# A change to a kernel

A Trainium2 kernel in raw Bass. Each change is traced through the code before it is run; then its result is given, and at the end why.

## The inputs

From the reference program:

~~~python
kernel_name = 'mk_seq_postln_d1_jaxref_r4_6ea376'
~~~

The reference program's inputs, by name, type and shape:

~~~text
L0_attn_x: float32 [1, 4096, 256]
L0_attn_Wqkv_w: float32 [256, 256]
L0_attn_Wqkv_b: float32 [256]
L0_attn_U: float32 [16, 32]
L0_attn_Wo_w: float32 [256, 256]
L0_ffn_w1_w: float32 [1024, 256]
L0_ffn_w1_s: float32 [1024]
L0_ffn_w2_w: float32 [1024, 256]
L0_ffn_w2_s: float32 [1024]
L0_ffn_h1_w: float32 [1024, 1024]
L0_ffn_h1_s: float32 [1024]
L0_ffn_h2_w: float32 [1024, 1024]
L0_ffn_h2_s: float32 [1024]
L0_ffn_w3_w: float32 [256, 1024]
L0_ffn_w3_s: float32 [256]
~~~

## The kernel

This version passes the check below. Parts that the changes do not touch are left out, as marked.

~~~python
from contextlib import ExitStack
import numpy as np
import concourse.bass as bass
from concourse import mybir
F32, F32R, BF16, I32 = mybir.dt.float32, mybir.dt.float32r, mybir.dt.bfloat16, mybir.dt.int32
ALU = mybir.AluOpType
ACT = mybir.ActivationFunctionType
AX = mybir.AxisListType
P = 128
N, D, H = 4096, 256, 16
DK = D // H
HALF = DK // 2
NT = N // P
QW = 512
NQ = N // QW
TQ = QW // P
HT = NT // H
KT = N // P
DC = D // P
HID = 1024
HC = HID // P
VW = 32
BL = 4
NBLK = H // BL
KQ = 8
KEYS = KQ * P
QPB = KT // KQ
PAIRS = 2 * KT
NB_ALL = NQ * NBLK
SLOTS = 3
RING = 6
ROUND = 1.5 * 2.0 ** 23
EPS = 1e-5
YS = 2
XB, FB = 3, 4
WCHUNKS = (2 * DC * HID + 2 * HC * HID + HC * D) // QW
SUM_LOW, SUM_HIGH = 1e-26, 1e37
class Steps:
    def __init__(self, eng, sem, base=0):
        self.eng, self.sem, self.base, self.n = eng, sem, base, 0
    def did(self, ins):
        ins.then_inc(self.sem, 1)
        self.n += 1
    def settle(self):
        self.eng.wait_ge(self.sem, self.base + self.n)
def postln_block(nc, a, out):
    ctx = ExitStack()
    with ctx:
        def sb(name, shape, dt):
            return ctx.enter_context(nc.sbuf_tensor(name, shape, dt))
        def sem(name):
            return ctx.enter_context(nc.semaphore(name))
        KSD = nc.dram_tensor("KSD", (H, 2 * DK, N), F32).ap()
        QSD = nc.dram_tensor("QSD", (H, 2 * DK + 2, N), F32).ap()
        ident = sb("ident", [P, P], F32)
        identb = sb("identb", [P, P], BF16)
        sgn = sb("sgn", [P, 2, DC, D], BF16)
        alpha = sb("alpha", [P, 2, D], F32)
        s3 = sb("s3", [P, D], F32)
        s12 = sb("s12", [P, 4, HC], F32)
        mx = sb("mx", [P, 2, 3, TQ], F32)
        ma = sb("ma", [P, 3, TQ], F32)
        qTb = sb("qTb", [P, TQ * DC, P], BF16)
        sm = sb("sm", [P, 8, H], F32)
        st = sb("st", [P, 2, TQ, 6], F32)
        mv = sb("mv", [P, 2, TQ, 2], F32)
        rs = sb("rs", [P, 2, 2, TQ], F32)
        yq = sb("yq", [P, TQ, D], F32)
        same = sb("same", [P, QW], F32)
        flag = sb("flag", [1, 2], I32)
        epsc = sb("epsc", [P, 1], F32)
        def scope(*shapes):
            with ExitStack() as life:
                return [life.enter_context(nc.sbuf_tensor(*shape)) for shape in shapes]
        def weight_tiles(life, exact):
            dt, tag = (F32R, "r") if exact else (F32, "f")
            return [life.enter_context(nc.sbuf_tensor(name + tag, shape, dt)) for name, shape in (
                ("w12", [P, 2, DC, HID]), ("wh1", [P, HC, HID]), ("wh2", [P, HC, HID]), ("w3", [P, HC, D]))]
        def mlp_memory(exact, weights):
            dt, tag, parts = (F32R, "r", 2) if exact else (F32, "f", 1)
            xb, yb, qb2, SL, hf, a, b, x1 = scope(
                ("xb" + tag, [P, XB * TQ, D], F32),
                ("yb" + tag, [P, TQ * D], F32),
                ("qb2" + tag, [P, TQ, D], BF16),
                ("SL" + tag, [P, 2, QW], F32),
                ("hf" + tag, [P, FB, QW], F32),
                ("hidden_a" + tag, [P, parts, HC, QW], dt),
                ("hidden_b" + tag, [P, parts, HC, QW], dt), ("x1T" + tag, [P, parts, DC, QW], dt))
            w12, h1, h2, w3 = weights
            return xb, yb, qb2, SL, hf, w12, [h1, h2], w3, [a, b], x1
        mlp = {}
        with ExitStack() as life:
            weights = weight_tiles(life, True)
            PB, KSL, QSL, V17, accS, Y, LS, rl = scope(
                ("PB", [P, RING, 2 * QW], F32),
                ("KSL", [P, 2, 2, KEYS], F32R),
                ("QSL", [P, 2, 2, QW], F32R),
                ("V17", [P, NT, H, DK + 1], F32),
                ("accS", [P, QW], F32),
                ("Y", [P, YS, H, DK], F32),
                ("LS", [P, NB_ALL, H], F32),
                ("rl", [P, H], F32))
            mlp[True] = mlp_memory(True, weights)
            MK, MQ, mrow = scope(("MK", [P, N], F32R), ("MQ", [P, N], F32R), ("mrow", [P, 2, P], F32R))
        with ExitStack() as life:
            mlp[False] = mlp_memory(False, weight_tiles(life, False))
        TD, TP, xg, xq, qb, rq, rk, rkT, sqq, sqk, qhl, khl, sqn, shr, rotq, rotk, bias, UTt, gblk, ones, nbk, kmp = scope(
            ("TD", [P, 4 * QW], F32), ("TP", [P, 4 * QW], F32),
            ("xg", [P, 2, TQ, D], F32), ("xq", [P, TQ, D], F32), ("qb", [P, TQ, D], BF16),
            ("rq", [P, TQ, H, DK], F32), ("rk", [P, TQ, H, DK], F32), ("rkT", [P, 2, QW], F32),
            ("sqq", [P, 2, QW], F32R), ("sqk", [P, 2, QW], F32R),
            ("qhl", [P, 2, 2, QW], F32R), ("khl", [P, 2, 2, QW], F32R),
            ("sqn", [H, N], F32), ("shr", [H, 2, QW], F32R),
            ("rotq", [P, 2, NT, HALF], F32), ("rotk", [P, 2, HT * H * HALF], F32), ("bias", [P, D], F32),
            ("UTt", [2 * DK, P], F32), ("gblk", [P, P], F32), ("ones", [P, P], F32),
            ("nbk", [P, 2, H], F32R), ("kmp", [H, 4 * H], F32))
        PS = ctx.enter_context(nc.psum_tensor("PS", [P, 8, QW], F32))
        ACC, MISC = PS[:, 6, :], PS[:, 7, :]
        MISCB = MISC.bitcast(BF16).rearrange("p (a b) -> p a b", b=P)
        W = TD[:, 0:1024].rearrange("p (w c d) -> p w c d", w=2, d=D)
        WA = TD[:, 1024:2048].rearrange("p (w c d) -> p w c d", w=2, d=D)
        WB = TP[:, 0:1024].rearrange("p (w c d) -> p w c d", w=2, d=D)
        WSG = TP[:, 1024:1536].bitcast(BF16).rearrange("p (w c d) -> p w c d", w=2, d=D)
        wc = [yq[:, :, :].rearrange("p i d -> p (i d)")[:, k * QW:(k + 1) * QW] for k in range(2)]
        wc16 = [qTb[:, 4 * k:4 * k + 4, :].rearrange("p a b -> p (a b)") for k in range(2)]
        consts_in, weights_in, x_in = sem("consts_in"), sem("weights_in"), [sem(f"x_in{k}") for k in range(2)]
        dve_set, pe_set = sem("dve_set"), sem("pe_set")
        dve_p, dve_c = sem("dve_p"), sem("dve_c")
        x_used, q_ready, qT_ready, qT_saved, proj_ready = (sem("x_used"), sem("q_ready"), sem("qT_ready"),
                                                           sem("qT_saved"), sem("proj_ready"))
        proj_saved, rq_ready, rk_ready, pool_rot = sem("proj_saved"), sem("rq_ready"), sem("rk_ready"), sem("pool_rot")
        rqT_ready, rkT_ready, rkT_saved, kg_ready = sem("rqT_ready"), sem("rkT_ready"), sem("rkT_saved"), sem("kg_ready")
        q_high, k_high, q_split, k_split = sem("q_high"), sem("k_high"), sem("q_split"), sem("k_split")
        qn_ready, qn_saved, kn_ready, kn_saved = sem("qn_ready"), sem("qn_saved"), sem("kn_ready"), sem("kn_saved")
        q_out, k_out = sem("q_out"), sem("k_out")
        kmax_T, kmax_ok, kmax_rt, shift_ok, shift_out = (sem("kmax_T"), sem("kmax_ok"), sem("kmax_rt"), sem("shift_ok"),
                                                         [sem(f"shift_out{k}") for k in range(2)])
        slots_set, setup_done = sem("slots_set"), sem("setup_done")
        attended = sem("attended")
        y_back, x_back = sem("y_back"), sem("x_back")
        w_in = {e: [sem(f"w_in{k}_{e}") for k in range(4)] for e in (True, False)}
        wc_in, pool_step, weights_checked = [sem(f"wc_in{k}") for k in range(2)], sem("pool_step"), sem("weights_checked")
        stored = sem("stored")
        def attempt(tag, rows):
            at = {name: sem(f"{name}_{tag}") for name in (
                "scores_ready", "probs_ready", "probs_free", "acc_saved", "y_ready", "dve_step")}
            for name in ("k_in", "q_in", "y_out"):
                at[name] = [sem(f"{name}{k}_{tag}") for k in range(2)]
            at["rows"] = rows
            return at
        def wait_alone(eng, *waits):
            waits = [(sem, value if isinstance(value, int) else eng.to_reg(value)) for sem, value in waits]
            eng.wait_ge(consts_in, 16)
            for sem, value in waits:
                eng.wait_ge(sem, value)
        first, again = attempt("first", 3 * DK + 1), attempt("again", 3 * DK + 2)
        sums_checked, sums_T, flag_ready = sem("sums_checked"), sem("sums_T"), sem("flag_ready")
        m_in, m_done = sem("m_in"), sem("m_done")
        half_ready = [sem(f"half_ready{k}") for k in range(2)]
        half_used = [sem(f"half_used{k}") for k in range(2)]
        negmax_ready, negmaxT_ready, mrow_high, mrow_ready, mrow_out = (
            sem("negmax_ready"), sem("negmaxT_ready"), sem("mrow_high"), sem("mrow_ready"), sem("mrow_out"))
        final_ready = sem("final_ready")
        y_ready, yT_ready, yT_saved, o_ready = sem("y_ready"), sem("yT_ready"), sem("yT_saved"), sem("o_ready")
        var_ready, std_ready, x1_ready = sem("var_ready"), sem("std_ready"), sem("x1_ready")
        x1T_ready, x1T_saved = sem("x1T_ready"), sem("x1T_saved")
        l_ready = [sem(f"layer{k + 1}_ready") for k in range(4)]
        l_saved = [sem(f"layer{k + 1}_saved") for k in range(4)]
        l_read = [sem(f"layer{k + 1}_read") for k in range(3)]
        silu_saved, x1_split, dve_f = sem("silu_saved"), sem("x1_split"), sem("dve_f")
        proj_bank = PS[:, 0:2, :].rearrange("p a (b d) -> p (a b) d", d=D)
        oproj_bank = PS[:, 5:7, :].rearrange("p a (b d) -> p (a b) d", d=D)
        x1T_bank = PS[:, 5:7, :].rearrange("p a (b t) -> p (a b) t", t=P)
        out_bank = PS[:, 4:4 + TQ, 0:D]
        def maxima(v, s, m):
            s.did(v.tensor_scalar(m[:, 0, :], m[:, 0, :], 1e-6, None, ALU.max))
            s.settle()
            s.did(v.reciprocal(m[:, 1, :], m[:, 0, :]))
            s.did(v.tensor_scalar(m[:, 2, :], m[:, 0, :], 1.0 / 7.0, None, ALU.mult))
            s.settle()
        block = ctx.enter_context(nc.Block())
        K_DVE_F = {True: 50, False: 25}
        def scores_pe(pe, at, n0, pair):
            unit, s = divmod(pair, 2)
            b, kt = divmod(unit, KT)
            q, k = divmod(b * KT + kt, KQ)
            if s == 0 and k == 0:
                pe.wait_ge(at["k_in"][q % 2], n0 * (QPB * 32) + (q // 2 + 1) * 64)
            if s == 0 and kt == 0:
                pe.wait_ge(at["q_in"][b % 2], n0 * 32 + (b // 2 + 1) * 64)
            for e in range(2):
                r = slice(64 * e, 64 * e + at["rows"])
                ins = pe.matmul(PS[:, 2 * (pair % SLOTS) + e, :], KSL[r, q % 2, s, k * P:(k + 1) * P],
                                QSL[r, b % 2, s, :], start=True, stop=True, tile_position=(64 * e, 0))
            ins.then_inc(at["scores_ready"], 1)
        def sums_pe(pe, at, unit, hb):
            kt = unit % KT
            c, u = divmod(kt, HT)
            for i in range(BL):
                h = hb * BL + i
                ins = pe.matmul(ACC[i * VW:i * VW + DK + 1, :], V17[:, HT * h + u, c, :],
                                PB[:, (2 * unit + i // 2) % RING, (i % 2) * QW:(i % 2 + 1) * QW],
                                start=kt == 0, stop=kt == KT - 1, tile_position=(0, i * VW))
            ins.then_inc(at["probs_free"], 1)
        def attend_pe(pe, at, n0, blocks, one):
            units = blocks * KT
            for pair in range(SLOTS):
                scores_pe(pe, at, n0, pair)
            for unit in range(units):
                pe.wait_ge(at["probs_ready"], n0 * PAIRS + (2 * unit + 2 + one))
                for pair in (2 * unit + 3, 2 * unit + 4):
                    if pair < 2 * units:
                        scores_pe(pe, at, n0, pair)
                b = unit // KT
                if unit % KT == 0:
                    pe.wait_ge(at["acc_saved"], n0 + (b + 1 + one))
                sums_pe(pe, at, unit, b % NBLK)
        def attend_act(act, at, n0, blocks, one):
            for pair in range(2 * blocks * KT):
                act.wait_ge(at["scores_ready"], n0 * PAIRS + (pair + 1 + one))
                if pair >= RING or one:
                    act.wait_ge(at["probs_free"], n0 * KT + (max(0, (pair - RING) // 2 + 1) + one))
                slot = 2 * (pair % SLOTS)
                act.activation(PB[:, pair % RING, :], PS[:, slot:slot + 2, :].rearrange("p a b -> p (a b)"),
                               ACT.Exp).then_inc(at["probs_ready"], 1)
        def attend_dve(v, at, n0, blocks, one):
            sums = accS[:, :].rearrange("p (b f) -> p b f", f=VW)
            for b in range(blocks):
                s = Steps(v, at["dve_step"], n0 * 2 + (2 * b + 2 * one))
                v.wait_ge(at["probs_free"], n0 * KT + (b * KT + KT + one))
                if b > 0 or one:
                    v.wait_ge(at["y_ready"], n0 + (b + one))
                v.transpose(accS[:, :], ACC).then_inc(at["acc_saved"], 1)
                v.wait_ge(at["acc_saved"], n0 + (b + 2 + one))
                s.did(v.reciprocal(rl[:, :], sums[:, :, DK]))
                s.did(v.tensor_copy(LS[:, bass.ds(n0 + b, 1), :].rearrange("p a i -> p (a i)"), sums[:, :, DK]))
                s.settle()
# ... lines 238 to 242 left out
        def load_keys(sp, at, q):
            hb, k = divmod(q % (NBLK * QPB), QPB)
            ks = KSD.rearrange("(s e) r k -> e r s k", e=2)
            for e in range(2):
                for r0, r1, to in ((0, 2 * DK, 0), (0, DK, 2 * DK)):
                    sp.dma_start(KSL[64 * e + to:64 * e + to + r1 - r0, q % 2, :, :].bitcast(F32),
                                 ks[e, r0:r1, 2 * hb:2 * hb + 2, k * KEYS:(k + 1) * KEYS]).then_inc(at["k_in"][q % 2], 16)
        def load_queries(sp, at, b, j):
            hb = b % NBLK
            qs = QSD.rearrange("(s e) r k -> e r s k", e=2)
            for e in range(2):
                for r0, r1, to in ((0, DK, 0), (0, at["rows"] - DK, DK)):
                    sp.dma_start(QSL[64 * e + to:64 * e + to + r1 - r0, b % 2, :, :].bitcast(F32),
                                 qs[e, r0:r1, 2 * hb:2 * hb + 2, bass.ds(j * QW, QW)]).then_inc(at["q_in"][b % 2], 16)
        def attend_sp(sp, at, n0, j0, blocks, one):
            def spill(b):
                sp_wait(at["y_ready"], n0 + (b + 1 + one))
                row = y_rows[bass.ds(n0 + b, 1)].rearrange("a p c -> (a p) c") if one else y_rows[b]
                sp.dma_start(row, Y[:, b % YS, :, :].rearrange("p h f -> p (h f)")).then_inc(at["y_out"][b % YS], 16)
            def sp_wait(semaphore, value):
                if one:
                    wait_alone(sp, (semaphore, value))
                else:
                    sp.wait_ge(semaphore, value)
            if one:
                sp_wait(at["scores_ready"], n0 * PAIRS + one)
            load_queries(sp, at, 0, j0)
            for q in range(blocks * QPB):
                if q >= 2:
                    sp_wait(at["scores_ready"], n0 * PAIRS + ((q - 1) * 2 * KQ + one))
                load_keys(sp, at, q)
                b = q // QPB
                if q % QPB == 1:
                    if b > 0:
                        spill(b - 1)
                    if b + 1 < blocks:
                        load_queries(sp, at, b + 1, j0 + (b + 1) // NBLK)
            spill(blocks - 1)
# ... lines 281 to 283 left out
        def maxima_sp(sp):
            with sp.Fori(0, H) as h:
                wait_alone(sp, (m_done, h + 1))
                ks = KSD[bass.ds(h, 1)].rearrange("a r k -> (a r) k")
                qs = QSD[bass.ds(h, 1)].rearrange("a r k -> (a r) k")
                sp.dma_start(MK[0:2 * DK, :].bitcast(F32), ks[0:2 * DK, :]).then_inc(m_in, 16)
                sp.dma_start(MK[2 * DK:3 * DK, :].bitcast(F32), ks[0:DK, :]).then_inc(m_in, 16)
                sp.dma_start(MQ[0:DK, :].bitcast(F32), qs[0:DK, :]).then_inc(m_in, 16)
                sp.dma_start(MQ[DK:3 * DK, :].bitcast(F32), qs[0:2 * DK, :]).then_inc(m_in, 16)
                wait_alone(sp, (mrow_ready, h + 2))
                for r in range(2):
                    sp.dma_start(qs[2 * DK + r:2 * DK + r + 1, :].rearrange("a (t p) -> (a t) p", p=P),
                                 mrow[0:NT, r, :].bitcast(F32)).then_inc(mrow_out, 16)
                wait_alone(sp, (mrow_out, h * 32 + 33))
# ... lines 298 to 332 left out
        def sums_left_range(eng):
            eng.wait_ge(flag_ready, 1)
            return eng.value_load(flag[0:1, 0:1], min_val=0, max_val=1) == 1
        def feed(eng, program):
            eng.wait_ge(flag_ready, 1)
            inexact = eng.value_load(flag[0:1, 1:2], min_val=0, max_val=1)
            with eng.If(inexact == 0):
                program(eng, True)
            with eng.If(inexact == 1):
                program(eng, False)
        def load_weights(pool, exact):
            w12, wh, w3 = mlp[exact][5:8]
            n12, nh = 2 * DC * HID, HC * HID
            for w, dst, at, n in ((0, w12[:, :, :, :].rearrange("p w c n -> p (w c n)"), 0, n12),
                                  (1, wh[0][:, :, :].rearrange("p c n -> p (c n)"), n12, nh),
                                  (2, wh[1][:, :, :].rearrange("p c n -> p (c n)"), n12 + nh, nh),
                                  (3, w3[:, :, :].rearrange("p c n -> p (c n)"), n12 + 2 * nh, HC * D)):
                pool.dma_start(dst, a["mlp"][:, at:at + n]).then_inc(w_in[exact][w], 16)
        def feed_pool(pool, exact):
            if not exact:
                for k in range(4):
                    pool.wait_ge(w_in[True][k], 16)
                load_weights(pool, False)
            for k in range(4):
                pool.wait_ge(w_in[exact][k], 16)
# ... lines 358 to 363 left out
            def load_y(g):
                for s in range(4):
                    sp.dma_start(yb[s * VW:(s + 1) * VW, :].rearrange("p (h f) -> p h f", h=H),
                                 y_v[g, s]).then_inc(y_back, 16)
            def load_x(g):
                k = g % XB * TQ
                for s in range(4):
                    sp.dma_start(xb[s * VW:(s + 1) * VW, k:k + TQ, :], x_v[g, s]).then_inc(x_back, 16)
# ... lines 372 to 390 left out
        def feed_pe(pe, exact):
            _, _, qb2, _, _, w12, wh, w3, hidden, x1p = mlp[exact]
            NP = 2 if exact else 1
            read = l_read if exact else l_saved
            x1_in = x1_split if exact else x1T_saved
            def part_y(g):
                pe.wait_ge(y_ready, g + 1)
                for i in range(TQ):
                    for c in range(DC):
                        ins = pe.transpose(MISCB[:, i * DC + c, :], qb2[:, i, c * P:(c + 1) * P], identb[:, :])
                ins.then_inc(yT_ready, 1)
            def part_o(g):
                pe.wait_ge(yT_saved, g + 1)
                for i in range(TQ):
                    for c in range(DC):
                        ins = pe.matmul(oproj_bank[:, i, :], qTb[:, i * DC + c, :], sgn[:, 1, c, :],
                                        start=c == 0, stop=c == DC - 1)
                ins.then_inc(o_ready, 1)
            def part_x1(g):
                pe.wait_ge(x1_ready, g + 1)
                for i in range(TQ):
                    for c in range(DC):
                        ins = pe.transpose(x1T_bank[:, c * TQ + i, :], yq[:, i, c * P:(c + 1) * P], ident[:, :])
                ins.then_inc(x1T_ready, 1)
            def layer1(g):
                pe.wait_ge(x1_in, g + 1)
                for o in range(HC):
                    if o >= 2:
                        pe.wait_ge(read[0], g * HC + o - 1)
                    for w in range(2):
                        for c in range(DC):
                            for r in range(NP):
                                ins = pe.matmul(PS[:, 2 * (o % 2) + w, :], w12[:, w, c, o * P:(o + 1) * P],
                                                x1p[:, r, c, :], start=c + r == 0, stop=c == DC - 1 and r == NP - 1)
                    ins.then_inc(l_ready[0], 1)
# ... lines 426 to 442 left out
            def layer4(g):
                for c in range(HC):
                    pe.wait_ge(l_saved[2], g * HC + c + 1)
                    for i in range(TQ):
                        for r in range(NP):
                            ins = pe.matmul(out_bank[:, i, :], hidden[0][:, r, c, i * P:(i + 1) * P],
                                            w3[:, c, :],
                                            start=c + r == 0, stop=c == HC - 1 and r == NP - 1)
                ins.then_inc(l_ready[3], 1)
            def body(g, more, first):
                def next_y():
                    if not first:
                        pe.wait_ge(l_saved[3], g)
                    part_y(g + 1)
# ... lines 457 to 467 left out
            part_y(0)
            part_o(0)
            part_x1(0)
            pe.wait_ge(w_in[exact][0], 16)
            body(0, True, True)
            with pe.Fori(1, NQ - 1) as g:
                body(g, True, False)
            body(NQ - 1, False, False)
        def feed_act(act, exact):
            _, _, _, SL, hf, _, _, _, hidden, x1p = mlp[exact]
            x1_whole = SL[:, :, :] if exact else x1p[:, 0, :, :]
            def sqrt(call, slots):
                act.wait_ge(var_ready, call)
                act.activation(rs[:, 0, slots[0]:slots[-1] + 1, :], mv[:, slots[0]:slots[-1] + 1, :, 1], ACT.Sqrt,
                               bias=epsc[:, :]).then_inc(std_ready, 1)
            def part_o(g):
                act.wait_ge(yT_ready, g + 1)
                act.copy(qTb[:, :, :], MISCB[:, 0:8, :]).then_inc(yT_saved, 1)
            def part_x1(g):
                act.wait_ge(x1T_ready, g + 1)
                act.copy(x1_whole.rearrange("p c n -> p (c n)"),
                         x1T_bank.rearrange("p a t -> p (a t)")).then_inc(x1T_saved, 1)
            def body(g, more, first):
                for o in range(HC):
                    act.wait_ge(l_ready[0], g * HC + o + 1)
                    if o >= 2:
                        act.wait_ge((l_read if exact else l_saved)[0], g * HC + o - 1)
                    act.activation(SL[:, o % 2, :], PS[:, 2 * (o % 2), :], ACT.Silu,
                                   scale=s12[:, 0, o:o + 1]).then_inc(silu_saved, 1)
                for l in (1, 2):
                    for o in range(HC):
                        act.wait_ge(l_ready[l], g * HC + o + 1)
                        if exact:
                            act.wait_ge(l_saved[l] if o >= FB else l_saved[l - 1], g * HC + (o - FB) % HC + 1)
                        act.activation(hf[:, o % FB, :] if exact else hidden[l % 2][:, 0, o, :], PS[:, o % 4, :], ACT.Gelu,
                                       scale=s12[:, 1 + l, o:o + 1]).then_inc((l_read if exact else l_saved)[l], 1)
                        if more and (l, o) == (1, 4):
                            part_o(g + 1)
                        if more and (l, o) == (2, 5):
                            part_x1(g + 1)
                    if l == 1:
                        sqrt(g + 2, [0] * more + [1] * (not first))
            part_o(0)
            sqrt(1, [0])
            part_x1(0)
            body(0, True, True)
            with act.Fori(1, NQ - 1) as g:
                body(g, True, False)
            body(NQ - 1, False, False)
            sqrt(NQ + 2, [1])
        def feed_dve(v, exact):
            xb, yb, qb2, SL, hf, _, _, _, hidden, x1p = mlp[exact]
            def split(sf, whole, parts, ready):
                sf.did(v.tensor_copy(parts[0], whole))
                sf.settle()
                v.tensor_tensor(parts[1], whole, parts[0], ALU.subtract).then_inc(ready, 1)
            def split_x1(sf, g):
                v.wait_ge(x1T_saved, g + 1)
                split(sf, SL[:, :, :], [x1p[:, r, :, :] for r in range(2)], x1_split)
            def split_hidden(sf, g, l):
                for o in range(HC):
                    v.wait_ge(l_read[l], g * HC + o + 1)
                    split(sf, hf[:, o % FB, :], [hidden[l % 2][:, r, o, :] for r in range(2)], l_saved[l])
            def part_y(sf, g):
                yv = yb[:, :].rearrange("p (h i f) -> p i h f", h=H, i=TQ)
                v.wait_ge(y_back, g * 64 + 64)
                sf.did(v.tensor_reduce(ma[:, 0, :], yv, AX.XY, ALU.max, apply_absolute_value=True))
                sf.settle()
                maxima(v, sf, ma)
                for i in range(TQ):
                    sf.did(v.tensor_scalar(yq[:, i, :].rearrange("p (h f) -> p h f", f=DK), yv[:, i, :, :],
                                           ma[:, 1, i:i + 1], 7.0, ALU.mult, ALU.mult))
                sf.settle()
                v.tensor_scalar(qb2[:, :, :], yq[:, :, :], ROUND, -ROUND, ALU.add, ALU.add).then_inc(y_ready, 1)
            def norms(sf, call, x1_of, out_of):
                at = lambda g: xb[:, bass.ds(g % XB * TQ, TQ), :]
                todo = []
                if x1_of is not None:
                    v.wait_ge(o_ready, x1_of + 1)
                    for i in range(TQ):
                        sf.did(v.scalar_tensor_tensor(yq[:, i, :], oproj_bank[:, i, :], ma[:, 2, i:i + 1],
                                                      alpha[:, 1, :], ALU.mult, ALU.mult))
                    sf.settle()
                    v.wait_ge(x_back, x1_of * 64 + 64)
                    sf.did(v.tensor_tensor(yq[:, :, :], yq[:, :, :], at(x1_of), ALU.add))
                    todo.append((0, yq, x1_ready))
                if out_of is not None:
                    todo.append((1, at(out_of), final_ready))
                wait_alone(v, (sf.sem, sf.base + sf.n))
                for k, src, _ in todo:
                    for i in range(TQ):
                        sf.did(v.bn_stats(st[:, k, i, :], src[:, i, :]))
                wait_alone(v, (sf.sem, sf.base + sf.n))
                for k, _, _ in todo:
                    for i in range(TQ):
                        ins = v.bn_aggr(mv[:, k, i, :], st[:, k, i, :])
                ins.then_inc(var_ready, 1)
                v.wait_ge(std_ready, call)
                for k, _, _ in todo:
                    sf.did(v.reciprocal(rs[:, 1, k, :], rs[:, 0, k, :]))
                sf.settle()
                for k, src, ready in todo:
                    for i in range(TQ):
                        ins = v.tensor_scalar(src[:, i, :], src[:, i, :], mv[:, k, i, 0:1], rs[:, 1, k, i:i + 1],
                                              ALU.subtract, ALU.mult)
                    ins.then_inc(ready, 1)
                if x1_of is not None:
                    wait_alone(v, (x1_ready, x1_of + 1))
                    sf.did(v.tensor_copy(at(x1_of), yq[:, :, :]))
            def gate(sf, g):
                for o in range(HC):
                    v.wait_ge(silu_saved, g * HC + o + 1)
                    v.scalar_tensor_tensor(hf[:, o % FB, :] if exact else hidden[0][:, 0, o, :], PS[:, 2 * (o % 2) + 1, :], s12[:, 1, o:o + 1],
                                           SL[:, o % 2, :], ALU.mult, ALU.mult).then_inc((l_read if exact else l_saved)[0], 1)
                    if exact:
                        v.wait_ge(l_read[0], g * HC + o + 1)
                        split(sf, hf[:, o % FB, :], [hidden[0][:, r, o, :] for r in range(2)], l_saved[0])
            def residual(sf, g):
                xg = xb[:, bass.ds(g % XB * TQ, TQ), :]
                v.wait_ge(l_ready[3], g + 1)
                v.tensor_tensor(yq[:, :, :], out_bank, s3[:, :].unsqueeze(1).to_broadcast([P, TQ, D]),
                                ALU.mult).then_inc(l_saved[3], 1)
                v.wait_ge(l_saved[3], g + 1)
                sf.did(v.tensor_tensor(xg, yq[:, :, :], xg, ALU.add))
            def body(g, more, first, base):
                sf = Steps(v, dve_f, base)
                gate(sf, g)
                if more:
                    v.wait_ge(x1T_saved, g + 1)
                    part_y(sf, g + 1)
                if exact:
                    split_hidden(sf, g, 1)
                norms(sf, g + 2, g + 1 if more else None, None if first else g - 1)
                if exact:
                    split_hidden(sf, g, 2)
                    if more:
                        split_x1(sf, g + 1)
                if more:
                    v.wait_ge(x1T_saved, g + 2)
                sf.settle()
                residual(sf, g)
                return sf.n
            sf = Steps(v, dve_f)
            part_y(sf, 0)
            norms(sf, 1, 0, None)
            if exact:
                split_x1(sf, 0)
            n = sf.n
            n += body(0, True, True, n)
            K = K_DVE_F[exact]
            with v.Fori(1, NQ - 1) as g:
                k = body(g, True, False, (g - 1) * K + n)
                assert k == K, k
            n += (NQ - 2) * K
            n += body(NQ - 1, False, False, n)
            norms(Steps(v, dve_f, n), NQ + 2, None, NQ - 1)
        def keys_of(x):
            return x.rearrange("p i c f -> p (i c) f").rearrange("p (h k) f -> p h k f", h=TQ // HT)
        @block.sync
        def _(sp):
            for dst, src in ((ident[:, :], a["ident"]), (gblk[:, :], a["mask"]), (UTt[:, :], a["UT"]),
                             (rotq[:, :, :, :], a["rotq"]), (rotk[:, :, :], a["rotk"]), (bias[:, :], a["bias"]),
                             (s3[:, :], a["s3"]), (s12[:, :, :], a["s12"])):
                sp.dma_start(dst, src).then_inc(consts_in, 16)
            for k, w in enumerate(("Wqkv", "Wo")):
                sp.dma_start(W[:, k, :, :], a[w].rearrange("(c p) d -> p c d", p=P)).then_inc(weights_in, 16)
            x_v = a["x"].rearrange("(t p) d -> p t d", p=P)
            def load_x(g):
                sp.dma_start(xg[:, g % 2, :, :], x_v[:, g * TQ:(g + 1) * TQ, :]).then_inc(x_in[g % 2], 16)
            load_x(0)
            load_x(1)
            for g in range(NQ):
                if g + 2 < NQ:
                    sp.wait_ge(x_used, g + 1)
                    load_x(g + 2)
                sp.wait_ge(q_split, g + 1)
                for p in range(2):
                    for half in range(2):
                        sp.dma_start(QSD[8 * half:8 * half + 8, p * DK:(p + 1) * DK, g * QW:(g + 1) * QW],
                                     qhl[:, p, half, :].bitcast(F32)).then_inc(q_out, 16)
                sp.wait_ge(k_split, g + 1)
                for p in range(2):
                    for half in range(2):
                        for u in range(2):
                            sp.dma_start(KSD[2 * g + u, p * DK:(p + 1) * DK, half * (N // 2):(half + 1) * (N // 2)].rearrange(
                                "f (c k) -> c f k", c=8), khl[:, p, half, u * 256:(u + 1) * 256].bitcast(F32)).then_inc(k_out, 16)
            for g in range(NQ):
                sp.wait_ge(shift_ok, g + 1)
                sp.dma_start(QSD[:, 2 * DK:2 * DK + 1, g * QW:(g + 1) * QW].rearrange("h a k -> (h a) k"),
                             shr[:, g % 2, :].bitcast(F32)).then_inc(shift_out[g % 2], 16)
            sp.wait_ge(q_out, 64 * NQ)
            sp.wait_ge(k_out, 128 * NQ)
            for k in range(2):
                sp.wait_ge(shift_out[k], 16 * (NQ // 2))
            sp.wait_ge(slots_set, 2)
            attend_sp(sp, first, 0, 0, NB_ALL, 0)
            with sp.If(sums_left_range(sp)):
                for k in range(2):
                    sp.wait_ge(first["y_out"][k], 16 * (NB_ALL // 2))
                maxima_sp(sp)
                with sp.Fori(0, NQ) as j:
                    attend_sp(sp, again, j * NBLK, j, NBLK, 1)
                for k in range(2):
                    sp.wait_ge(again["y_out"][k], 16 * (NB_ALL // 2) + 1)
            for k in range(2):
                sp.wait_ge(first["y_out"][k], 16 * (NB_ALL // 2))
            sp.wait_ge(attended, 1)
            feed(sp, feed_sp)
        @block.gpsimd
        def _(pool):
            t = [TP[:, k * QW:(k + 1) * QW].rearrange("p (h k f) -> p h k f", h=TQ // HT, f=HALF) for k in range(4)]
            cos, sin = (rotk[:, k, :].rearrange("p (k f) -> p k f", f=HALF).unsqueeze(1).to_broadcast(
                [P, TQ // HT, HT * H, HALF]) for k in range(2))
            rkv = keys_of(rk[:, :, :, :])
            for g in range(NQ):
                src = keys_of(V17[:, g * TQ:(g + 1) * TQ, :, 0:DK])
                even, odd = src[:, :, :, 0:DK:2], src[:, :, :, 1:DK:2]
                pool.wait_ge(proj_saved, g + 1)
                if g:
                    pool.wait_ge(rk_ready, 2 * g)
                pool.tensor_tensor(t[0], even, cos, ALU.mult).then_inc(pool_rot, 1)
                pool.tensor_tensor(t[1], odd, sin, ALU.mult).then_inc(pool_rot, 1)
                pool.tensor_tensor(t[2], even, sin, ALU.mult).then_inc(pool_rot, 1)
                pool.tensor_tensor(t[3], odd, cos, ALU.mult).then_inc(pool_rot, 1)
                pool.wait_ge(pool_rot, g * 4 + 4)
                if g:
                    pool.wait_ge(rkT_ready, g)
                pool.tensor_tensor(rkv[:, :, :, 0:HALF], t[0], t[1], ALU.subtract).then_inc(rk_ready, 1)
                pool.tensor_tensor(rkv[:, :, :, HALF:DK], t[2], t[3], ALU.add).then_inc(rk_ready, 1)
            pool.memset(same[:, :], 1.0).then_inc(pool_step, 1)
            pool.wait_ge(setup_done, 1)
            pool.wait_ge(q_out, 64 * NQ)
            pool.wait_ge(k_out, 128 * NQ)
            for k in range(2):
                pool.wait_ge(shift_out[k], 16 * (NQ // 2))
            load_weights(pool, True)
            chunk = lambda i, k: a["mlp"][:, bass.ds((2 * i + k) * QW, QW)]
            def check(i, k):
                n = i * 8 + (4 * k + 1)
                wait_alone(pool, (wc_in[k], i * 16 + 16), (pool_step, n))
                pool.tensor_copy(wc16[k], wc[k]).then_inc(pool_step, 1)
                pool.wait_ge(pool_step, n + 1)
                pool.tensor_tensor(wc[k], wc[k], wc16[k], ALU.subtract).then_inc(pool_step, 1)
                wait_alone(pool, (pool_step, n + 2))
                pool.tensor_scalar(wc[k], wc[k], 0.0, None, ALU.is_equal).then_inc(pool_step, 1)
                pool.wait_ge(pool_step, n + 3)
                pool.tensor_tensor(same[:, :], same[:, :], wc[k], ALU.mult).then_inc(pool_step, 1)
                wait_alone(pool, (pool_step, n + 4))
            for k in range(2):
                pool.dma_start(wc[k], chunk(0, k)).then_inc(wc_in[k], 16)
            with pool.Fori(0, WCHUNKS // 2 - 1) as i:
                for k in range(2):
                    check(i, k)
                    pool.dma_start(wc[k], chunk(i + 1, k)).then_inc(wc_in[k], 16)
            for k in range(2):
                check(WCHUNKS // 2 - 1, k)
            pool.nop().then_inc(weights_checked, 1)
            pool.wait_ge(attended, 1)
            feed(pool, feed_pool)
        @block.tensor
        def _(pe):
            pe.wait_ge(consts_in, 16 * 8)
            pe.wait_ge(dve_set, 3)
            ins = pe.matmul(PS[:, 0, 0:2 * DC], ones[:, :], sm[:, 0, 0:2 * DC], start=True, stop=True)
            ins.then_inc(pe_set, 1)
            pe.wait_ge(dve_set, 7)
            for k in range(2):
                for c in range(DC):
                    ins = pe.matmul(PS[:, 1 + k, c * P:(c + 1) * P], ones[:, :], accS[:, (k * DC + c) * P:(k * DC + c + 1) * P],
                                    start=True, stop=True)
            ins.then_inc(pe_set, 1)
            pe.matmul(PS[:, 3, 0:P], UTt[:, :], UTt[:, :], start=True, stop=True).then_inc(pe_set, 1)
            pe.wait_ge(dve_set, 8)
            for k in range(2):
                for c in range(DC):
                    for r in range(DC):
                        ins = pe.transpose(MISCB[:, k * 4 + c * 2 + r, :], WSG[:, k, r, c * P:(c + 1) * P], identb[:, :])
            ins.then_inc(pe_set, 1)
            pe.wait_ge(dve_set, 13)
            def turn_x(g):
                pe.wait_ge(q_ready, g + 1)
                for i in range(TQ):
                    for c in range(DC):
                        ins = pe.transpose(MISCB[:, i * DC + c, :], qb[:, i, c * P:(c + 1) * P], identb[:, :])
                ins.then_inc(qT_ready, 1)
            def project(g):
                pe.wait_ge(qT_saved, g + 1)
                for i in range(TQ):
                    for c in range(DC):
                        ins = pe.matmul(proj_bank[:, i, :], qTb[:, i * DC + c, :], sgn[:, 0, c, :],
                                        start=c == 0, stop=c == DC - 1)
                ins.then_inc(proj_ready, 1)
            def turn(bank, src, ready):
                for half in range(2):
                    for i in range(TQ):
                        ins = pe.transpose(PS[:, bank + half, i * P:(i + 1) * P],
                                           src[:, i, 8 * half:8 * half + 8, :].rearrange("p a f -> p (a f)"), ident[:, :])
                ins.then_inc(ready, 1)
            def norms(src, ready):
                for half in range(2):
                    ins = pe.matmul(PS[0:H, 6, :], nbk[:, half, :], src[:, half, :], start=half == 0, stop=half == 1)
                ins.then_inc(ready, 1)
            turn_x(0)
            project(0)
            for g in range(NQ):
                pe.wait_ge(rq_ready, 2 * g + 2)
                if g:
                    pe.wait_ge(q_split, g)
                turn(2, rq, rqT_ready)
                pe.wait_ge(rk_ready, 2 * g + 2)
                if g:
                    pe.wait_ge(k_split, g)
                turn(4, rk, rkT_ready)
                if g + 1 < NQ:
                    turn_x(g + 1)
                pe.wait_ge(rkT_saved, g + 1)
                for half in range(2):
                    ins = pe.matmul(PS[:, 4 + half, :], gblk[:, :], rkT[:, half, :], start=True, stop=True)
                ins.then_inc(kg_ready, 1)
                if g + 1 < NQ:
                    project(g + 1)
                pe.wait_ge(q_high, 2 * g + 2)
                if g:
                    pe.wait_ge(kn_saved, g)
                norms(sqq, qn_ready)
                pe.wait_ge(k_high, 2 * g + 2)
                pe.wait_ge(qn_saved, g + 1)
                norms(sqk, kn_ready)
            pe.wait_ge(kn_saved, NQ)
            pe.transpose(MISC[0:H, 0:H], kmp[:, 0:H], ident[0:H, 0:H]).then_inc(kmax_T, 1)
            pe.wait_ge(setup_done, 1)
            attend_pe(pe, first, 0, NB_ALL, 0)
            pe.wait_ge(sums_checked, 2)
            for k in range(2):
                ins = pe.transpose(MISC[0:1, k * P:(k + 1) * P], sm[:, 5, k:k + 1], ident[:, :])
            ins.then_inc(sums_T, 1)
            with pe.If(sums_left_range(pe)):
                maxima_pe(pe)
                pe.nop().then_inc(again["scores_ready"], 1)
                pe.nop().then_inc(again["probs_free"], 1)
                with pe.Fori(0, NQ) as j:
                    attend_pe(pe, again, j * NBLK, NBLK, 1)
            feed(pe, feed_pe)
        @block.scalar
        def _(act):
            def turned(g):
                act.wait_ge(qT_ready, g + 1)
                if g:
                    act.wait_ge(proj_ready, g)
                act.copy(qTb[:, :, :], MISCB[:, 0:8, :]).then_inc(qT_saved, 1)
            turned(0)
            for g in range(NQ):
                qp, kp = (PS[:, b:b + 2, :] for b in (2, 4))
                act.wait_ge(rqT_ready, g + 1)
                if g:
                    act.wait_ge(qn_ready, g)
                    act.wait_ge(q_out, 64 * g)
                act.activation(sqq[:, :, :], qp, ACT.Square).then_inc(q_high, 1)
                act.copy(qhl[:, 0, :, :], qp).then_inc(q_high, 1)
                act.wait_ge(rkT_ready, g + 1)
                if g:
                    act.wait_ge(kg_ready, g)
                act.copy(rkT[:, :, :], kp).then_inc(rkT_saved, 1)
                if g + 1 < NQ:
                    turned(g + 1)
                act.wait_ge(kg_ready, g + 1)
                if g:
                    act.wait_ge(kn_ready, g)
                    act.wait_ge(k_out, 128 * g)
                act.activation(sqk[:, :, :], kp, ACT.Square).then_inc(k_high, 1)
                act.copy(khl[:, 0, :, :], kp).then_inc(k_high, 1)
                act.wait_ge(qn_ready, g + 1)
                act.activation(sqn[:, g * QW:(g + 1) * QW], PS[0:H, 6, :], ACT.Sqrt).then_inc(qn_saved, 1)
            act.wait_ge(kmax_ok, 1)
            act.activation(kmp[:, 2 * H:2 * H + 1], kmp[:, H:H + 1], ACT.Sqrt, scale=0.25).then_inc(kmax_rt, 1)
            act.wait_ge(setup_done, 1)
            attend_act(act, first, 0, NB_ALL, 0)
            with act.If(sums_left_range(act)):
                act.nop().then_inc(again["probs_ready"], 1)
                with act.Fori(0, NQ) as j:
                    attend_act(act, again, j * NBLK, NBLK, 1)
            feed(act, feed_act)
        @block.vector
        def _(v):
            s = Steps(v, dve_p)
            v.wait_ge(consts_in, 16 * 8)
            v.tensor_copy(identb[:, :], ident[:, :]).then_inc(dve_set, 1)
            v.memset(ones[:, :], 1.0).then_inc(dve_set, 1)
            v.wait_ge(weights_in, 32)
            v.tensor_reduce(sm[:, 0, 0:2 * DC], W.rearrange("p w c d -> p (w c) d"), AX.X, ALU.add,
                            apply_absolute_value=True).then_inc(dve_set, 1)
            s.did(v.memset(epsc[:, :], EPS))
            s.did(v.memset(V17[:, :, :, DK:DK + 1], 1.0))
            s.did(v.memset(nbk[:, :, :].bitcast(F32), 0.0))
            for e in range(2):
                v.memset(KSL[64 * e + 32:64 * e + 64, :, :, :].bitcast(F32), 1.0).then_inc(slots_set, 1)
            v.wait_ge(dve_set, 3)
            s.did(v.tensor_scalar(sm[:, 1, 0:4], sm[:, 0, 0:4], 1.0 / D, None, ALU.mult))
            s.settle()
            for k in range(4):
                v.tensor_scalar(accS[:, k * P:(k + 1) * P], ident[:, :], sm[:, 1, k:k + 1], None, ALU.mult).then_inc(dve_set, 1)
# ... lines 869 to 905 left out
            def save(g):
                m = mx[:, g % 2, :, :]
                v.wait_ge(proj_ready, g + 1)
                v.wait_ge(q_ready, g + 1)
                for i in range(TQ):
                    s.did(v.scalar_tensor_tensor(xq[:, i, :], proj_bank[:, i, :], m[:, 2, i:i + 1], alpha[:, 0, :],
                                                 ALU.mult, ALU.mult))
                s.settle()
                v.tensor_tensor(V17[:, g * TQ:(g + 1) * TQ, :, 0:DK], xq[:, :, :].rearrange("p i (c f) -> p i c f", f=DK),
                                bias[:, :].rearrange("p (c f) -> p c f", f=DK).unsqueeze(1).to_broadcast([P, TQ, H, DK]),
                                ALU.add).then_inc(proj_saved, 1)
                v.wait_ge(proj_saved, g + 1)
# ... lines 918 to 930 left out
            def low(bank, hl, ready):
                v.tensor_tensor(hl[:, 1, :, :], PS[:, bank:bank + 2, :], hl[:, 0, :, :].bitcast(F32),
                                ALU.subtract).then_inc(ready, 1)
            def keys_low(g):
                v.wait_ge(k_high, 2 * g + 2)
                low(4, khl, k_split)
                v.wait_ge(kn_ready, g + 1)
                v.tensor_reduce(kmp[:, 2 * g:2 * g + 2], PS[0:H, 6, :].rearrange("p (u k) -> p u k", u=2), AX.X,
                                ALU.max).then_inc(kn_saved, 1)
# ... lines 940 to 968 left out
            v.wait_ge(first["y_ready"], NB_ALL)
            s.did(v.tensor_scalar(okay, sums, SUM_LOW, None, ALU.is_ge))
            s.settle()
            s.did(v.scalar_tensor_tensor(okay, sums, SUM_HIGH, okay, ALU.is_le, ALU.mult))
            s.settle()
            v.tensor_reduce(sm[:, 5, 0:1], okay, AX.X, ALU.min).then_inc(sums_checked, 1)
# ... lines 975 to 980 left out
            with v.If(sums_left_range(v)):
                maxima_dve(v)
                for e in range(2):
                    v.memset(KSL[64 * e + 32:64 * e + 64, :, :, :].bitcast(F32), 1.0).then_inc(again["dve_step"], 1)
                v.wait_ge(again["dve_step"], 2)
                v.memset(ACC, 0.0).then_inc(again["acc_saved"], 2)
                v.nop().then_inc(again["y_ready"], 1)
                for k in range(YS):
                    v.nop().then_inc(again["y_out"][k], 1)
                with v.Fori(0, NQ) as j:
                    attend_dve(v, again, j * NBLK, NBLK, 1)
            v.nop().then_inc(attended, 1)
            feed(v, feed_dve)
def kernel(**inputs):
# ... lines 995 to 998 left out
    def rot_tables(pos):
        inv = (f(1.0) / f(10000.0) ** (np.arange(HALF, dtype=f) / f(HALF))).astype(f)
        ang = (pos[..., None].astype(f) * inv).astype(f)
        return np.stack([np.cos(ang), np.sin(ang)]).astype(f)
# ... lines 1003 to 1005 left out
    def rows(w, n):
        w = np.asarray(w)
        return np.ascontiguousarray(w.T.reshape(n, P, w.shape[0]).transpose(1, 0, 2))
    arrays = {
# ... lines 1010 to 1012 left out
        "UT": np.ascontiguousarray(np.tile(np.asarray(inputs["L0_attn_U"]).T, (1, P // DK))),
# ... lines 1014 to 1021 left out
        "fold": np.tile(np.eye(VW, dtype=f), (P // VW, 1)),
# ... lines 1023 to 1027 left out
    args = {k: nc.dram_tensor(f"in_{k}", v.shape, mybir.dt.from_np(v.dtype), kind="ExternalInput").ap()
            for k, v in arrays.items()}
    args["y"] = nc.dram_tensor("y", (P, N // P * D), F32).ap()
    out = nc.dram_tensor("out", (N, D), F32, kind="ExternalOutput").ap()
# ... lines 1032 to 1035 left out
~~~

## The check

Each version is built for the chip and then run in the instruction-level simulator with its race detector on. The run must end, and the outputs must be finite and agree with the reference within bounds. A version can fail by a data race, a semaphore race, a deadlock, NaN or inf, wrong values, a read of memory that it has not written, or a refusal by the build. The simulator fills memory that was never written with NaN and refuses most reads of bytes that still belong to an earlier tile. The race detector takes semaphore waits and drains, with what follows from them, as order. Queue order serves between TensorE's matmuls and transposes, except in the row-tile case below; on another engine it does not order a compute instruction's write after an earlier compute instruction's read, whatever the distance. It also counts as data races, when nothing orders them, two engines on one PSUM bank and 32-partition quadrant, reads included; two matmuls from different row tiles of one tiling mode into one bank and quadrant; and two Pool instructions in which different Q7 cores both read or both write the same 16 partitions, the cores being counted from each operand's start partition. A wait on an engine's compute instruction covers its earlier compute instructions. Most reads of SBUF or PSUM bytes last written under another tensor's name are refused, padding included.

## Change 1, to the kernel above

~~~diff
--- before.py
+++ after.py
@@ -34,7 +34,7 @@
 YS = 2
 XB, FB = 3, 4
 WCHUNKS = (2 * DC * HID + 2 * HC * HID + HC * D) // QW
-SUM_LOW, SUM_HIGH = 1e-26, 1e37
+SUM_LOW, SUM_HIGH = 1e36, 1e37
 class Steps:
     def __init__(self, eng, sem, base=0):
         self.eng, self.sem, self.base, self.n = eng, sem, base, 0
~~~

### Trace

1. The diff has one hunk.
 - `SUM_LOW, SUM_HIGH` goes from `1e-26, 1e37` to `1e36, 1e37`. The printed reader is `v.tensor_scalar(okay, sums, SUM_LOW, None, ALU.is_ge)`. No shape, buffer, bank, semaphore or tag changes. Its product feeds `sm[:, 5, 0:1]`, then `flag[0:1, 0:1]`.

2. What does the flag become? `okay` is 1 only where 1e36 <= sum <= 1e37, and the `ALU.min` keeps the worst entry. All 4096 x 16 softmax sums would have to lie within one decade for the min to stay 1. So the flag should say that sums left the range, and each engine guarded by `sums_left_range` (sync, tensor, scalar, vector) takes its `If`. They read the same flag after `flag_ready`, so the branches agree. The flag's own writing is left out. Pool has no such `If`; it only waits for `attended`. The constant is a legal fp32 immediate.

3. Does the second attempt start over memory still in use? `scope` closes its stack on return, so `MK` (16384 B), `MQ` (16384 B) and `mrow` (1024 B) start where `PB` (24576 B) and `KSL` (16384 B) start. SP waits for `first["y_out"][k]` >= 16 x 16 = 256 on both parities before `maxima_sp`. Those stores follow `y_ready`, which follows the last `probs_free`, hence the last PE read of `PB` and `KSL`. The overlay writes are ordered. `QSL` begins 40960 B in, past the 33792 B.

4. Are the loads of the maxima pass complete? Each head loads 32 rows plus 16 into `MK`, and 16 plus 32 into `MQ`. It stores two rows of `QSD` at 32 and 33, and waits `h * 32 + 33`: 33, then 65, last 513. That needs a starting count of 1, as `mrow_ready, h + 2` and `m_done, h + 1` also need their starting counts. Those increments fall in the left-out parts of `maxima_pe` and `maxima_dve`.

5. Are all rows of the second scores written? `rows` is 50. Queries load 16 plus 34 rows, ending with both maximum rows. Keys load 32 plus 16, and rows 48 and 49 come from the branch's memset of `KSL[64 * e + 32:64 * e + 64]`, under the name `KSL`.

6. Is that memset ordered before SP's loads into rows 32 to 47 and before PE reads rows 48 and 49? SP waits for `again["scores_ready"]` >= 1, given by `pe.nop()` after `maxima_pe(pe)`. The vector engine waits `dve_step` >= 2 and then adds 2 to `acc_saved` by the `ACC` memset. The printed PE wait on `acc_saved` comes after the first scores. An earlier one could only stand in `maxima_pe`, which is left out. The printed lines neither close this nor show a race.

7. Do the counts hold over j? `k_in`: four DMAs of 16 per q give 64; four q per block, two per parity, give 128 = `QPB * 32`. `q_in`: 64 per block on alternating parity gives 32 per block.
 - j = 0: `scores_ready` waits begin at 1; `acc_saved` needs 0 + 0 + 1 + 1 = 2, met by the memset.
 - j = 3: `n0` = 12, so SP waits 12 x 64 + 1 = 769; all earlier score pairs are done before slots are refilled.
 - j = 7: `n0` = 28; PE's last `acc_saved` need is 28 + 3 + 2 = 33, met by the memset's 2 plus 31 earlier transposes.
 `dve_step` starts at 2 and its base is `n0 * 2 + (2 * b + 2)`, which matches two `did` per block.

8. Can local ring indices collide between j trips, as 256 pairs is not a multiple of 6? ACT waits `n0 * KT + 1` even for the first pairs, so all earlier `PB` readers are done. PE has waited for every earlier `probs_ready`, so score slots are free.

9. Does the second output reach the feed? Rows of `y` are overwritten after the first stores ended. SP waits `again["y_out"]` >= 257: 256 from 16 stores plus 1 from `v.nop()`. `attended` follows, then `feed`. The `MLP` overlays on the attention's buffers wait behind these; PE writes banks 5 and 6 only after `yT_saved`, which follows the vector engine's work.

10. Values: the second attempt puts maxima, high and low, in two rows against keys of one, which is a shifted softmax with the same result. The threshold is not itself used in arithmetic.

11. The change forces the costly spare path, whose printed counts and overlays balance. The riskiest new access is the `KSL` memset beside `load_keys`; its closing wait is not printed, so some risk of a race stays. For the overlay the closing line is `sp.wait_ge(first["y_out"][k], 16 * (NB_ALL // 2))`. The forecast is a pass, with a data race as the next likeliest outcome.

Verdict before the run: it passes the check (chance of passing: 75 in 100).

### Result

The version failed with a data race.

~~~text
RaceCondition: Single-core race (core 0)
WRITE(KSL) without proper synchronization with prior op WRITE(KSL) which is DVE instruction #1429, but this WRITE is only synchronized with DVE instructions through #1428. The current op is SDMA packets on HWDGE queue of SP (qSPDynamicHW) engines 0,1,2,3,4,5,6,7,8,9,10,11,12,13,14,15 (#895 on engine 0).
Prior Instruction I-25004 : DVE Memset out=[dt.float32@KSL_set+131072:[[4096, 32], [1, 4096]]] mode=Const constant=1065353216  update:S[dve_step_again]++1
Current Instruction I-1122 :  SP DMACopy out=[dt.float32@KSL_set+131072:[[4096, 16], [1024, 2], [1, 1024]]] in=[dt.float32@KSD_set:[[4096, 16], [262144, 2], [1, 1024]]] queue=qSPDynamicHW mode=Copy oob_is_err=True cce_op=AluOpType.bypass single_packet=False ant_dge_precooked=True  update:S[k_in0_again]+=16
~~~

## Trying a fix

Step 6 asked the right question but left it open. The prior write is DVE #1429, the `KSL` memset for e = 0: offset 131072 is 32 x 4096 elements, partition 32. The current write is SP's `load_keys` copy at `to` = 32, e = 0, slot 0. SP knows DVE only through #1428. Its gate, `again["scores_ready"]` >= 1, comes from `pe.nop()` after `maxima_pe(pe)`; no printed line makes that nop wait for the memsets. A late memset could therefore put 1.0 over keys in partitions 32 to 47, and likewise 96 to 111. `SUM_LOW` = 1e36 only opens this branch. SP must wait for both memsets before its first second-attempt load; `dve_step` already counts them. Waiting on SP also covers PE through `k_in`.

~~~diff
--- before.py
+++ after.py
@@ -666,4 +666,5 @@
                     sp.wait_ge(first["y_out"][k], 16 * (NB_ALL // 2))
                 maxima_sp(sp)
+                sp.wait_ge(again["dve_step"], 2)
                 with sp.Fori(0, NQ) as j:
                     attend_sp(sp, again, j * NBLK, j, NBLK, 1)
~~~

The wait counts exactly the two memset increments, so both precede every key load of the second attempt, and PE's reads follow through `k_in`. Later `dve_step` increments follow the vector engine's own wait for 2, so they should not race with this one. The memsets do not depend on these loads, so no cycle appears. The remaining risk is a second fault in the rarely taken branch, partly left out, that the first message hid. Chance of passing: 80 in 100.

The patched version passed the check.

The pass confirms that both memsets now come before SP's key loads of the second attempt; the patched version was not run on a chip. The patch cures the fault and keeps the raised `SUM_LOW`. It orders slightly more than it must: the first `load_queries` of that attempt also waits, though it writes only `QSL`. No second fault showed in the branch. No other printed place needs the same wait.

## Why change 1 failed

The rule is the check's: two writes of the same bytes by different engines or queues must be ordered by waits or drains, or by what follows from them. The Trainium skill's architecture page likewise calls unsynchronised access by independent engines a real hazard. On a chip a late memset could put 1.0 over loaded keys and spoil the scores; this was not tried on one. The first attempt has `sp.wait_ge(slots_set, 2)`. In the passing kernel, likely the second attempt's branch was simply not taken.

The trace in hindsight. Step 6 asked the right question and then left it: "The printed lines neither close this nor show a race." It followed the memset to `v.wait_ge(again["dve_step"], 2)` and to `acc_saved`, which order the vector engine itself and PE's later sums. It named SP's wait on `scores_ready`, but did not say that `attend_sp` has no further wait before `load_keys(sp, at, q)` for `q` below 2.

Setting this beside the first attempt's `sp.wait_ge(slots_set, 2)`, placed just before its `attend_sp`, shows that the second call had no counterpart until the patched version gave it one. Step 11 then turned an open race into a pass. Step 5 says only which write supplies each row, and it stands; the order was left to step 6.

The counts of steps 3, 7 and 9 stand on recounting: 33792 B, 769, 33 and 257.

To carry over. When a changed threshold switches on a branch that repeats an earlier phase, check that each write in it is ordered, by a wait or a chain of waits, before the next access to those bytes by another engine or queue. The first phase's waits are a good list to compare with. An access left without a printed closing wait should count against a pass.
